# A change to a kernel

A Trainium2 kernel in raw Bass. Each change is traced through the code before it is run; then its result is given, and at the end why.

## The inputs

From the reference program:

~~~python
kernel_name = 'mk_conv_attn_hybrid_d2_conv_nhwc768_r4_b21587'
~~~

The reference program's inputs, by name, type and shape:

~~~text
x: float32 [16, 16, 16, 192]
L0_conv_W1: float32 [48, 192]
L0_conv_b1: float32 [48]
L0_conv_W2: float32 [192, 48]
L0_conv_b2: float32 [192]
L1_attn_Wq: float32 [192, 192]
L1_attn_bq: float32 [192]
L1_attn_Wk: float32 [192, 16]
L1_attn_bk: float32 [16]
L1_attn_Wv: float32 [192, 16]
L1_attn_bv: float32 [16]
L1_ffn_gate_w: float32 [8, 192]
L1_ffn_gate_bank: float32 [8, 192, 384]
L1_ffn_up_bank: float32 [8, 192, 384]
L1_ffn_down_bank: float32 [8, 384, 192]
~~~

## The kernel

This version passes the check below. Parts that the changes do not touch are left out, as marked.

~~~python
from contextlib import ExitStack
import concourse.bass as bass
from concourse import mybir
F32 = mybir.dt.float32
F32R = mybir.dt.float32r
I32 = mybir.dt.int32
ALU = mybir.AluOpType
ACT = mybir.ActivationFunctionType
AX = mybir.AxisListType
P = 128
IMAGES, SIDE, C = 16, 16, 192
SEQ = SIDE * SIDE
TOKENS = IMAGES * SEQ
DH = 48
DP = 64
# ... lines 16 to 22 stand in the diff
QUADS = TILES // QT
HT, HR = 2, 4
LAG = 3
LAG_OUT = LAG + 1
RING = 2
XR = 12
AHEAD = 7
AT_ONCE = 3
YR = XR
SR = PADS = 4
TILES_USED = 2 * TOKENS // P + EXPERTS - 1
TILES_MAX = -(-TILES_USED // XR) * XR
GC = C + CB
ROW = GC + 8
EARLY = (QUADS - 2) * QT
EPS = 1e-5
SCALE = HD ** -0.5
def quad(i, s):
    return RING * i + s
def turned(i, r):
    return i + r // RING, r % RING
def made(n):
    return n + 1 + RING
def freed(n):
    return n + 1
def bcast(ap, axis, n):
    v = ap.unsqueeze(axis)
    shape = list(v.shape)
    shape[axis] = n
    return v.broadcast_to(shape)
def program(nc, x, xT, w1, w2, lowpass, wqkv, cos, sin, gate, wgu, down, tri, ident, iotas, ytab, out):
# ... lines 54 to 56 left out
    with ExitStack() as whole:
        def keep(name, shape, dt=F32):
            return whole.enter_context(nc.sbuf_tensor(name, shape, dt))
        wa_hi = keep("wa_hi", [P, EXPERTS, 2 * HID], F32R)
        wa_lo = keep("wa_lo", [P, EXPERTS, 2 * HID], F32R)
        wb_hi = keep("wb_hi", [P, EXPERTS, 2 * HID], F32R)
        wb_lo = keep("wb_lo", [P, EXPERTS, 2 * HID], F32R)
        wd = keep("wd", [P, EXPERTS, 3, 2, C], F32R)
# ... lines 65 to 68 left out
        xs = keep("xs", [P, TILES, C])
        shift, rstd = keep("shift", [P, TILES]), keep("rstd", [P, TILES])
        lg = keep("lg", [P, TILES, EXPERTS])
        wqa, wqb = keep("wqa", [P, QW]), keep("wqb", [CB + 1, QW])
        gate_w = keep("gate_w", [P, 6 * EXPERTS])
        cos_t, sin_t = keep("cos_t", [P, QT, 24]), keep("sin_t", [P, QT, 24])
        tables = [(dst[:, 2 * h:2 * h + 2, :], src.rearrange("(h p) d -> p h d", p=P))
                  for dst, src in ((cos_t, cos), (sin_t, sin)) for h in range(2)]
        later = [(wqa[:], wqkv[0:P, :]), (wqb[:], wqkv[P:C + 1, :]), (gate_w[:], gate)] + tables
        down_in = whole.enter_context(nc.semaphore("down_in"))
        conv_phase(nc, xs, shift, rstd, x_tiles, xT, w1, w2, lowpass, wgu, wa_hi, wa_lo, wb_hi, wb_lo, ytab, eye, ident,
                   later, down, wd, down_in)
        scattered = [whole.enter_context(nc.semaphore(f"scattered{s}")) for s in range(SR)]
        with ExitStack() as middle:
            choice = [middle.enter_context(nc.sbuf_tensor(n, [P, TILES, EXPERTS], F32)) for n in ("pr", "m1", "m2", "both", "gates", "desc")]
            attention_phase(nc, xs, shift, rstd, eye, wqa, wqb, cos_t, sin_t, gate_w, rows, row_tiles, wd, down_in, lg, choice, iotas[1], out, wa_hi)
            routing_phase(nc, lg, choice, tri, iotas, row_tiles, idx_map, tile_exp, switch, out, scattered)
        expert_phase(nc, eye, rows, out, wa_hi, wa_lo, wb_hi, wb_lo, wd, idx_map, tile_exp, switch, scattered)
class Scope:
    def __init__(self, nc, stack, phase):
        self.nc, self.stack, self.phase = nc, stack, phase
    def sb(self, name, shape, dt=F32):
        return self.stack.enter_context(self.nc.sbuf_tensor(f"{self.phase}_{name}", shape, dt))
    def ps(self, name, shape):
        return self.stack.enter_context(self.nc.psum_tensor(f"{self.phase}_{name}", shape, F32))
    def sem(self, name):
        return self.stack.enter_context(self.nc.semaphore(f"{self.phase}_{name}"))
def conv_phase(nc, xs, shift, rstd, x_tiles, xT, w1, w2, lowpass, wgu, wa_hi, wa_lo, wb_hi, wb_lo, ytab, eye, ident,
               later, down, wd, down_in):
    with ExitStack() as stack:
        a = Scope(nc, stack, "conv")
        w1a, w1b = a.sb("w1a", [P, P]), a.sb("w1b", [CB + 1, P])
        w2s = a.sb("w2s", [P, C])
# ... lines 102 to 109 left out
        w2_hi, w2_lo = a.sb("w2_hi", [P, C], F32R), a.sb("w2_lo", [P, C], F32R)
# ... lines 111 to 132 left out
        with nc.Block() as block:
            @block.sync
            def _(sp):
                sp.wait_ge(wide, 2)
                sp.dma_start(w1a[:, 0:DH], w1[0:P, :]).then_inc(w1_in, 16)
                sp.dma_start(w1b[:, 0:DH], w1[P:C + 1, :]).then_inc(w1_in, 16)
                def load(i, s):
                    q = quad(i, s)
                    sp.wait_ge(w1_done, freed(q))
                    sp.dma_start(xta[:, s, :], xT[0:P, bass.ts(q, QT * P)]).then_inc(xt_in[s], 16)
                    sp.dma_start(xtb[0:CB, s, :], xT[P:C, bass.ts(q, QT * P)]).then_inc(xt_in[s], 16)
                def load_rows(i, s):
                    at = bass.ts(quad(i, s), QT)
                    sp.dma_start(xs[:, at, :], x_tiles[:, at, :]).then_inc(x_in[s], 16)
                def load_weights(i, s):
                    q = quad(i, s)
                    sp.wait_ge(lo_done, freed(q))
                    sp.wait_ge(lob_done, freed(q))
                    sp.dma_start(stage[:, s, 0], wgu[0:P, q, :]).then_inc(stage_in[s], 16)
                    for k in range(2):
                        sp.dma_start(stage[k * CB:(k + 1) * CB, s, 1], wgu[P:C, q, :]).then_inc(stage_in[s], 16)
# ... lines 154 to 164 left out
                with sp.Fori(1, QUADS // RING) as i:
                    for s in range(RING):
                        load(i, s)
                        load_rows(i, s)
                        load_weights(*turned(i, s - 1))
                load_weights(QUADS // RING - 1, 1)
                for dst, src in later:
                    sp.dma_start(dst, src).then_inc(later_in, 16)
                for e in range(EXPERTS):
                    sp.dma_start(wd[:, e, :, 1, :].bitcast(F32),
                                 down[e].rearrange("(k p) c -> p k c", p=P)).then_inc(down_in, 16)
                sp.wait_ge(later_in, 16 * len(later))
            @block.tensor
            def _(pe):
# ... lines 179 to 183 left out
                def in_product(i, s):
                    q = quad(i, s)
                    pe.wait_ge(xt_in[s], 32 * i + 32)
                    pe.wait_ge(gelu_done, freed(q))
                    for t in range(QT):
                        at = ps_w1[:, s, t * P:(t + 1) * P]
                        nc.tensor.matmul(at, xta[:, s, bass.ts(t, P)], w1a[:], start=True, stop=False)
                        last = nc.tensor.matmul(at, xtb[:, s, bass.ts(t, P)], w1b[:], start=False, stop=True)
                    last.then_inc(w1_done, 1)
                def lowpass_product(i, s):
                    q = quad(i, s)
                    pe.wait_ge(g_lo_done, made(q))
                    pe.wait_ge(abs_done, freed(q))
# ... lines 197 to 202 left out
                def out_product(i, s):
                    q = quad(i, s)
                    pe.wait_ge(yt_lo_done, made(q))
                    pe.wait_ge(added, freed(q))
                    for m in range(2):
                        for h in range(2):
                            at = ps_c[:, s, m, h * C:(h + 1) * C]
                            both = yt_hl[:, s, m, bass.ts(h, P)]
                            nc.tensor.matmul(at, both, w2_hi[:], start=True, stop=False)
                            last = nc.tensor.matmul(at, both, w2_lo[:], start=False, stop=True)
# ... lines 213 to 217 left out
                with pe.Fori(1, QUADS // RING) as i:
# ... lines 219 to 224 left out
                last = QUADS // RING - 1
# ... lines 226 to 229 left out
            def _(act):
# ... lines 231 to 235 left out
                nc.scalar.activation(lp_hi[:], lp[:], ACT.Copy)
                nc.scalar.activation(w2_hi[:], w2s[:], ACT.Copy).then_inc(const_hi_done, 1)
                def gelu(i, s):
                    q = quad(i, s)
                    act.wait_ge(w1_done, made(q))
                    act.wait_ge(fft_done, freed(q))
                    act.wait_ge(g_lo_done, freed(q))
# ... lines 243 to 246 left out
                    nc.scalar.activation(g_hi[:, s], g[:, s], ACT.Copy).then_inc(gelu_done, 1)
                def magnitude(i, s):
                    q = quad(i, s)
                    act.wait_ge(fft_done, made(q))
                    act.wait_ge(w2_done, freed(q))
                    act.wait_ge(yt_lo_done, freed(q))
                    nc.scalar.activation(yt[:, s, :], ps_f[:, s, 0:SEQ], ACT.Abs, bias=y_bias[:, 0:1])
                    for m in range(2):
                        b = slice(DP * m, DP * (m + 1))
                        ins = nc.scalar.activation(yt_hl[b, s, m, :], ps_f[b, s, 0:SEQ], ACT.Abs, bias=y_bias[b, 0:1])
                    ins.then_inc(abs_done, 1)
                def split(i, s):
                    act.wait_ge(stage_in[s], 48 * i + 48)
                    nc.scalar.activation(wa_hi[:, quad(i, s), :], stage[:, s, 0], ACT.Copy)
                    nc.scalar.activation(wb_hi[:, quad(i, s), :], stage[:, s, 1], ACT.Copy).then_inc(hi_done, 1)
# ... lines 262 to 264 left out
                split(0, 0)
                with act.Fori(1, QUADS // RING) as i:
                    gelu(i, 0)
                    magnitude(i - 1, 1)
                    split(i - 1, 1)
                    gelu(i, 1)
                    magnitude(i, 0)
                    split(i, 0)
                last = QUADS // RING - 1
                magnitude(last, 1)
                split(last, 1)
            @block.gpsimd
            def _(pool):
# ... lines 278 to 285 left out
                def split(i, s):
                    q = quad(i, s)
                    pool.wait_ge(hi_done, made(q))
                    pool.sem_inc(pool_turn, 1)
                    nc.gpsimd.tensor_tensor(wa_lo[:, q, :], stage[:, s, 0], wa_hi[:, q, :].bitcast(F32),
                                            ALU.subtract).then_inc(lo_done, 1)
                def deviation(i, s):
                    row_deviation(nc, pool, quad(i, s), s, mv, vtmp, minus, half, shift, rstd, mv_done, eps_done,
                                  pow_done, mean_done, dev_done, pool_turn)
                split(0, 0)
                with pool.Fori(1, QUADS // RING) as i:
                    split(i - 1, 1)
                    deviation(i - 1, 0)
                    split(i, 0)
                    deviation(i - 1, 1)
                last = QUADS // RING - 1
                split(last, 1)
# ... lines 303 to 305 left out
            def _(dve):
# ... lines 307 to 316 left out
                def finish(i, s):
                    q = quad(i, s)
                    dve.wait_ge(x_in[s], 16 * i + 16)
                    dve.wait_ge(w2_done, made(q))
                    for m in range(2):
                        at = xs[:, bass.ts(2 * q + m, 2), :]
                        ins = nc.vector.tensor_tensor(
                            at, ps_c[:, s, m, 0:2 * C].rearrange("p (h c) -> p h c", h=2), at, ALU.add)
                    ins.then_inc(added, 1)
# ... lines 326 to 330 left out
                def g_low(i, s):
                    q = quad(i, s)
                    dve.wait_ge(gelu_done, made(q))
                    dve.wait_ge(fft_done, freed(q))
                    nc.vector.tensor_tensor(g_lo[:, s], g[:, s], g_hi[:, s].bitcast(F32),
                                            ALU.subtract).then_inc(g_lo_done, 1)
                def yt_low(i, s):
                    q = quad(i, s)
                    dve.wait_ge(abs_done, made(q))
                    dve.wait_ge(w2_done, freed(q))
                    for m in range(2):
                        b, o = slice(DP * m, DP * (m + 1)), slice(DP * (1 - m), DP * (2 - m))
                        ins = nc.vector.tensor_tensor(yt_hl[o, s, m, :], yt[b, s], yt_hl[b, s, m, :].bitcast(F32),
                                                      ALU.subtract)
                    ins.then_inc(yt_lo_done, 1)
                def split(i, s):
                    q = quad(i, s)
                    dve.wait_ge(hi_done, made(q))
                    nc.vector.tensor_tensor(wb_lo[:, q, :], stage[:, s, 1], wb_hi[:, q, :].bitcast(F32),
                                            ALU.subtract).then_inc(lob_done, 1)
# ... lines 351 to 353 left out
                split(0, 0)
                with dve.Fori(1, QUADS // RING) as i:
# ... lines 356 to 358 left out
                    split(i - 1, 1)
# ... lines 360 to 362 left out
                    split(i, 0)
                last = QUADS // RING - 1
# ... lines 365 to 367 left out
                split(last, 1)
def row_statistics(nc, dve, q, s, xs, stats, mv, written, stats_done, mv_done, pow_done, mean_done, dve_turn):
    dve.wait_ge(written, made(q))
    dve.sem_inc(dve_turn, 1)
    for t in range(QT):
        ins = nc.vector.bn_stats(stats[:, s, t, :], xs[:, QT * q + t, :])
    ins.then_inc(stats_done, 1)
    dve.wait_ge(stats_done, made(q))
    dve.wait_ge(pow_done, freed(q))
    dve.wait_ge(mean_done, freed(q))
    dve.sem_inc(dve_turn, 1)
    for t in range(QT):
        ins = nc.vector.bn_aggr(mv[:, s, t, :], stats[:, s, t, :])
    ins.then_inc(mv_done, 1)
def row_deviation(nc, pool, q, s, mv, vtmp, minus, half, shift, rstd, mv_done, eps_done, pow_done, mean_done,
# ... lines 383 to 385 left out
    nc.gpsimd.tensor_scalar(vtmp[:, s, :], mv[:, s, :, 1], EPS, None, ALU.add).then_inc(eps_done, 1)
    nc.gpsimd.tensor_scalar(minus[:, s, :], mv[:, s, :, 0], -1.0, None, ALU.mult).then_inc(mean_done, 1)
    pool.wait_ge(eps_done, made(q))
    pool.sem_inc(pool_turn, 1)
    nc.gpsimd.tensor_tensor(rstd[:, bass.ts(q, QT)], vtmp[:, s, :], half[:, 0:1].broadcast_to([P, QT]),
# ... lines 391 to 394 left out
    nc.gpsimd.tensor_tensor(shift[:, bass.ts(q, QT)], minus[:, s, :], rstd[:, bass.ts(q, QT)],
                            ALU.mult).then_inc(dev_done, 1)
def normalise(nc, q, xs, shift, rstd, dst):
    for t in range(QT):
        at = QT * q + t
        ins = nc.vector.tensor_scalar(dst[:, t, :], xs[:, at, :], rstd[:, bass.ds(at, 1)],
                                      shift[:, bass.ds(at, 1)], ALU.mult, ALU.add)
    return ins
def normalise_on_scalar(nc, q, xs, shift, rstd, dst):
    for t in range(QT):
        at = QT * q + t
        ins = nc.scalar.activation(dst[:, t, :], xs[:, at, :], ACT.Identity, bias=shift[:, bass.ds(at, 1)],
                                   scale=rstd[:, bass.ds(at, 1)])
    return ins
def transposes(nc, src, eye, bank_a, bank_b):
    for t in range(QT):
        nc.tensor.transpose(bank_a[:, bass.ts(t, P)], src[:, t, 0:P], eye[:])
        ins = nc.tensor.transpose(bank_b[0:CB, bass.ts(t, P)], src[:, t, P:C], eye[:])
    return ins
def attention_phase(nc, xs, shift, rstd, eye, wqa, wqb, cos_t, sin_t, gate_w, rows, row_tiles, wd, down_in, lg, choice, desc_table, out, wa_hi):
    pr, desc = choice[0], choice[5]
    with ExitStack() as stack:
        a = Scope(nc, stack, "attn")
# ... lines 418 to 424 stand in the diff
        score, diff = a.sb("score", [P, RING, QT * HEADS]), a.sb("diff", [P, RING, QT * HEADS])
        ex, den = a.sb("ex", [P, RING, QT * HEADS]), a.sb("den", [P, RING, QT * HEADS])
        rec, wt = a.sb("rec", [P, RING, QT * HEADS]), a.sb("wt", [P, RING, QT * HEADS])
        stats, mv = a.sb("stats", [P, RING, QT, 6]), a.sb("mv", [P, RING, QT, 2])
        vtmp, half = a.sb("vtmp", [P, RING, QT]), a.sb("half", [P, 1])
        minus = a.sb("minus", [P, RING, QT])
        zero = a.sb("zero", [P, ROW])
# ... lines 432 to 441 stand in the diff
        pv_done, res_done = a.sem("pv_done"), a.sem("res_done")
        stats_done, mv_done = a.sem("stats_done"), a.sem("mv_done")
        eps_done, pow_done, mean_done = (a.sem(n) for n in ("eps_done", "pow_done", "mean_done"))
        dev_done = a.sem("dev_done")
        hi_done, pool_turn, dve_turn = a.sem("hi_done"), a.sem("pool_turn"), a.sem("dve_turn")
        desc_in, early_chain = a.sem("desc_in"), a.sem("early_chain")
        early_less, early_ex, early_chosen, early_gates = (a.sem(n) for n in ("early_less", "early_ex", "early_chosen", "early_gates"))
        xr_done, rtr_done, rev_done = a.sem("xr_done"), a.sem("rtr_done"), a.sem("rev_done")
        rows_out = [a.sem(f"rows_out{s}") for s in range(RING)]
        base_out = [a.sem(f"base_out{s}") for s in range(RING)]
        out_tiles = out[0:TOKENS, :].rearrange("(t p) c -> p t c", p=P)
        last = QUADS // RING - 1
        with nc.Block() as block:
            @block.sync
            def _(sp):
# ... lines 457 to 461 left out
                def store(i, s):
                    q = quad(i, s)
                    sp.wait_ge(xr_done, made(q))
                    sp.dma_start(row_tiles[:, bass.ts(q, QT), 0:C], xr[:, s]).then_inc(rows_out[s], 16)
                    sp.dma_start(row_tiles[:, bass.ts(q, QT), C:GC], xr[:, s, :, P:C]).then_inc(rows_out[s], 16)
                    sp.wait_ge(res_done, made(q))
                    sp.dma_start(out_tiles[:, bass.ts(q, QT), :], xs[:, bass.ts(q, QT), :]).then_inc(base_out[s], 16)
                with sp.Fori(0, QUADS // RING) as i:
                    for s in range(RING):
                        store(i, s)
                sp.wait_ge(stored, 16)
                for s in range(RING):
                    sp.wait_ge(rows_out[s], 32 * (QUADS // RING + 1))
# ... lines 475 to 483 stand in the diff
                def turn(i, s):
                    q = quad(i, s)
# ... lines 486 to 539 stand in the diff
                    q = quad(i, s)
# ... lines 541 to 559 stand in the diff
                    nc.scalar.activation(ex[:, s], diff[:, s], ACT.Exp, scale=SCALE).then_inc(ex_done, 1)
                def split(e):
                    nc.scalar.activation(wd[:, e, :, 0, :], wd[:, e, :, 1, :].bitcast(F32), ACT.Copy).then_inc(hi_done, 1)
                def norm_route(i, s):
                    q = quad(i, s)
                    act.wait_ge(rows_out[s], 32 * i + 32)
# ... lines 566 to 587 stand in the diff
            @block.gpsimd
            def _(pool):
                for c in (pow_done, eps_done, mean_done, dev_done, kk_done, pv_done):
                    pool.sem_inc(c, RING)
                nc.gpsimd.memset(zero[:], 0.0).then_inc(filled, 1)
                nc.gpsimd.memset(half[:], -0.5).then_inc(filled, 1)
                pool.wait_ge(filled, 2)
                nc.gpsimd.memset(xb[CB:CB + 1, :, :], 1.0).then_inc(bias_row, 1)
# ... lines 596 to 606 stand in the diff
                    nc.gpsimd.tensor_tensor(kc[:], kr[:, :, 0:HD], cos_t[:, :, 0:HD], ALU.mult)
                    nc.gpsimd.tensor_tensor(kd[:], kr[:, :, 8:8 + HD], sin_t[:, :, 0:HD], ALU.mult).then_inc(rope_step, 1)
                    pool.wait_ge(rope_step, 3 * q + 3)
                    nc.gpsimd.tensor_tensor(kk[:, s], kc[:], kd[:], ALU.subtract).then_inc(kk_done, 1)
                def split(e):
                    pool.wait_ge(hi_done, e + 1)
                    pool.sem_inc(pool_turn, 1)
                    low = wd[:, e, :, 1, :]
                    nc.gpsimd.tensor_tensor(low, low.bitcast(F32), wd[:, e, :, 0, :].bitcast(F32), ALU.subtract)
# ... lines 616 to 633 stand in the diff
                    if n + 1 < QUADS:
                        rotate_key(*turned(0, n + 1))
# ... lines 636 to 643 stand in the diff
                for c in (xn_done, prod_done, score_done, diff_done, den_done, rec_done, wt_done, res_done,
                          stats_done, mv_done):
                    dve.sem_inc(c, RING)
                def norm(i, s):
                    q = quad(i, s)
                    dve.wait_ge(tr_done, freed(q))
# ... lines 650 to 660 stand in the diff
                    nc.vector.tensor_reduce(score[:, s], prod[:].rearrange("p t h d -> p (t h) d"), AX.X,
                                            ALU.add).then_inc(score_done, 1)
                    dve.wait_ge(score_done, made(q))
                    nc.vector.tensor_tensor(diff[:, s], score[:, s], score[:, s], ALU.subtract).then_inc(diff_done, 1)
                def weights(i, s):
                    q = quad(i, s)
                    dve.wait_ge(ex_done, made(q))
                    nc.vector.tensor_scalar(den[:, s], ex[:, s], float(HEADS), None, ALU.mult).then_inc(den_done, 1)
                    dve.wait_ge(den_done, made(q))
                    nc.vector.reciprocal(rec[:, s], den[:, s]).then_inc(rec_done, 1)
                    dve.wait_ge(rec_done, made(q))
                    dve.wait_ge(pv_done, freed(q))
                    nc.vector.tensor_tensor(wt[:, s], den[:, s], rec[:, s], ALU.mult).then_inc(wt_done, 1)
                def residual(i, s):
# ... lines 675 to 681 stand in the diff
                for n in range(RING):
                    norm(1, n)
                    scores(0, n)
                    if n:
                        residual(0, n - 1)
                    weights(0, n)
                with dve.Fori(1, last) as i:
                    for s in range(RING):
                        norm(i + 1, s)
                        scores(i, s)
                        residual(i - 1 + s, 1 - s)
                        weights(i, s)
                for s in range(RING):
                    scores(last, s)
                    residual(last - 1 + s, 1 - s)
                    weights(last, s)
                residual(last, 1)
                steps = [0]
                def then(ins):
                    ins.then_inc(early_chain, 1)
# ... lines 702 to 708 stand in the diff
                work.append(free[:, 2 * n:2 * n + 12 * EARLY].rearrange("p (k t) -> p k t", k=12))
                choose_experts(nc, dve, then, lg, choice, work, slice(0, EARLY), early_less, early_ex, early_chosen, early_gates)
def choose_experts(nc, dve, then, lg, choice, work, at, diff_done, ex_done, chosen, gates_done):
    pr, m1, m2, both, gates, desc = choice
    tmp, tmp2, red = work
    tt2, ts = nc.vector.tensor_tensor, nc.vector.tensor_scalar
    def reduce(dst, src, op):
        then(nc.vector.tensor_reduce(dst, src, AX.X, op))
    def over(ap):
        return bcast(ap, 2, EXPERTS)
    mx, sm, rs, p1, f1, p2, f2, dn, rd, g1, g2 = (red[:, k, :] for k in range(11))
    reduce(mx, lg[:, at], ALU.max)
    tt2(lg[:, at], lg[:, at], over(mx), ALU.subtract).then_inc(diff_done, 1)
    dve.wait_ge(ex_done, 1)
    reduce(sm, pr[:, at], ALU.add)
    then(nc.vector.reciprocal(rs, sm))
    then(tt2(pr[:, at], pr[:, at], over(rs), ALU.mult))
    reduce(p1, pr[:, at], ALU.max)
    then(tt2(tmp[:], pr[:, at], over(p1), ALU.is_equal))
    then(tt2(tmp2[:], tmp[:], desc[:, at], ALU.mult))
    reduce(f1, tmp2[:], ALU.max)
    then(tt2(m1[:, at], desc[:, at], over(f1), ALU.is_equal))
    then(nc.vector.scalar_tensor_tensor(out=tmp[:], in0=m1[:, at], scalar=-2.0, in1=pr[:, at],
                                        op0=ALU.mult, op1=ALU.add))
    reduce(p2, tmp[:], ALU.max)
    then(tt2(tmp2[:], tmp[:], over(p2), ALU.is_equal))
    then(tt2(tmp[:], tmp2[:], desc[:, at], ALU.mult))
    reduce(f2, tmp[:], ALU.max)
    then(tt2(m2[:, at], desc[:, at], over(f2), ALU.is_equal))
    tt2(both[:, at], m1[:, at], m2[:, at], ALU.add).then_inc(chosen, 1)
    then(tt2(dn, p1, p2, ALU.add))
    then(ts(dn, dn, 1e-8, None, ALU.add))
    then(nc.vector.reciprocal(rd, dn))
    tt2(g1, p1, rd, ALU.mult)
    then(tt2(g2, p2, rd, ALU.mult))
    tt2(tmp[:], m1[:, at], over(g1), ALU.mult)
    then(tt2(tmp2[:], m2[:, at], over(g2), ALU.mult))
    tt2(gates[:, at], tmp[:], tmp2[:], ALU.add).then_inc(gates_done, 1)
def routing_phase(nc, lg, choice, tri, iotas, row_tiles, idx_map, tile_exp, switch, out, scattered):
    E, T = EXPERTS, TILES
    pr, m1, m2, both, gates, desc = choice
    with ExitStack() as stack:
        a = Scope(nc, stack, "route")
        trit = a.sb("trit", [P, P])
        ones, zero = a.sb("ones", [P, P]), a.sb("zero", [P, C])
# ... lines 754 to 759 left out
        base = lg
# ... lines 761 to 775 left out
        diff_done, ex_done = a.sem("diff_done"), a.sem("ex_done")
# ... lines 777 to 780 left out
        with nc.Block() as block:
# ... lines 782 to 799 left out
            def _(act):
                act.wait_ge(diff_done, 1)
                nc.scalar.activation(pr[:, EARLY:T], lg[:, EARLY:T], ACT.Exp).then_inc(ex_done, 1)
                act.wait_ge(consts_in, 16 * len(consts))
                def token_at(i, s):
                    q = HR * i + s
                    act.wait_ge(hot_done, q + 1)
                    for k in range(2):
                        for t in range(HT):
                            ins = nc.scalar.activation(hot_a[:, s, k, t, :], hot_j[:, s, k, t, :], ACT.Copy,
                                                       scale=idp[:, k, bass.ds(HT * q + t, 1)])
                    ins.then_inc(hot_a_done, 1)
# ... lines 812 to 815 left out
            def _(pe):
# ... lines 817 to 820 left out
                flat = both[:].rearrange("p t e -> p (t e)")
                nc.tensor.matmul(ps_p[:, 0:T * E], trit[:], flat, start=True, stop=True)
                nc.tensor.matmul(ps_t[:, 0:T * E], ones[:], flat, start=True, stop=True).then_inc(counted, 1)
                for q in range(TILES // HT):
                    s = q % HR
                    pe.wait_ge(hot_a_done, q + 1)
                    for k in range(2):
                        for t in range(HT):
                            ins = nc.tensor.matmul(ps_m[:, 0:TILES_MAX], hot_b[:, s, k, t, :], hot_a[:, s, k, t, :],
                                                   start=(q + k + t == 0), stop=(q + k + t == TILES // HT - 1 + HT))
                    ins.then_inc(map_done, 1)
            @block.vector
            def _(dve):
                count = [0]
                def then(ins):
                    ins.then_inc(chain, 1)
                    count[0] += 1
                    dve.wait_ge(chain, count[0])
                tt2, ts = nc.vector.tensor_tensor, nc.vector.tensor_scalar
                def reduce(dst, src, op):
                    then(nc.vector.tensor_reduce(dst, src, AX.X, op))
                choose_experts(nc, dve, then, lg, choice, [v[:, EARLY:T] for v in (tmp, tmp2)] + [red[:, :, EARLY:T]],
                               slice(EARLY, T), diff_done, ex_done, chosen, gates_done)
# ... lines 844 to 847 left out
                then(nc.vector.tensor_tensor_scan(inc[:].rearrange(flat), first[:].rearrange(flat),
                                                  tot[:].rearrange(flat), 0.0, ALU.mult, ALU.add))
                then(ts(ce[:], inc[:, :, T - 1], float(P - 1), None, ALU.add))
                tt2(tot[:], inc[:], tot[:], ALU.subtract)
                then(nc.vector.tensor_copy(cei[:], ce[:]))
                then(ts(cei[:], cei[:], 7, None, ALU.arith_shift_right))
                then(nc.vector.tensor_copy(ce[:], cei[:]))
                then(nc.vector.tensor_tensor_scan(cum[:], ones[:, 0:E], ce[:], 0.0, ALU.mult, ALU.add))
                then(tt2(start[:], cum[:], ce[:], ALU.subtract))
                stt = nc.vector.scalar_tensor_tensor
                then(stt(out=tot[:], in0=bcast(start[:], 2, T), scalar=float(P), in1=tot[:], op0=ALU.mult, op1=ALU.add))
                then(tt2(base[:], ps_p[:, 0:T * E].rearrange("p (t e) -> p t e", e=E),
                         tot[:].rearrange("p e t -> p t e"), ALU.add))
                tt2(tmp[:], m1[:], base[:], ALU.mult)
                then(tt2(tmp2[:], m2[:], base[:], ALU.mult))
                nc.vector.tensor_reduce(pos[:, 0, :], tmp[:], AX.X, ALU.add)
                reduce(pos[:, 1, :], tmp2[:], ALU.add)
                then(nc.vector.tensor_copy(posi[:], pos[:]))
                ts(keyi[:, 0], posi[:], 7, None, ALU.arith_shift_right)
                then(ts(keyi[:, 1], posi[:], P - 1, None, ALU.bitwise_and))
                then(nc.vector.tensor_copy(keyb[:], keyi[:]))
                def hot(i, s):
                    q = HR * i + s
                    dve.wait_ge(map_done, q + 1)
                    keys = keyb[:, :, :, bass.ts(q, HT)]
                    tt2(hot_b[:, s], bcast(bcast(io[:], 1, HT), 1, 2), bcast(keys[:, 1], 3, P), ALU.is_equal)
                    tt2(hot_j[:, s], bcast(bcast(io[:, 0:TILES_MAX], 1, HT), 1, 2), bcast(keys[:, 0], 3, TILES_MAX),
# ... lines 875 to 878 left out
                then(tt2(ge[:], bcast(io[:, 0:TILES_MAX], 2, E), bcast(cum[:], 1, TILES_MAX), ALU.is_ge))
                reduce(e_j[:], ge[:], ALU.add)
                ts(tile_exp[:], e_j[:], float(E - 1), None, ALU.min)
                tt2(e_d[:, 1:TILES_MAX], e_j[:, 1:TILES_MAX], e_j[:, 0:TILES_MAX - 1], ALU.not_equal)
                then(nc.vector.memset(e_d[:, 0:1], 0.0))
                ts(switch[:], e_d[:], 16.0, None, ALU.mult)
                dve.wait_ge(map_done, TILES // HT + HR)
                then(nc.vector.tensor_copy(slot_v[:], ps_m[:, 0:TILES_MAX]))
                ts(slot_t[:], slot_v[:], 0.0, no_row[:, 0:1], ALU.is_equal, ALU.mult)
                then(stt(out=slot_0[:], in0=slot_v[:], scalar=0.0, in1=no_place[:], op0=ALU.is_equal, op1=ALU.mult))
                stt(out=idx_map[:, :, 0], in0=slot_v[:], scalar=-1.0, in1=slot_t[:], op0=ALU.add, op1=ALU.add)
                stt(out=idx_map[:, :, 1], in0=slot_v[:], scalar=-1.0, in1=slot_0[:], op0=ALU.add, op1=ALU.add)
def expert_phase(nc, eye, rows, out, wa_hi, wa_lo, wb_hi, wb_lo, wd, idx_map, tile_exp, switch, scattered):
    with ExitStack() as stack:
# ... lines 893 to 898 left out
        yy, y = a.sb("yy", [P, RING, 2, C]), a.sb("y", [P, YR, C])
# ... lines 900 to 912 left out
        with nc.Block() as block:
            @block.gpsimd
            def _(pool):
                def gather(j):
                    slot = j % XR
                    nc.gpsimd.indirect_dma_start(
                        xt[:, slot, :], None, rows.ap(),
                        bass.IndirectOffsetOnAxis(ap=idx_map[:, j, 0:1], axis=0)).then_inc(gathered[slot], 16)
                def scatter(j):
                    pool.wait_ge(y_done, made(j))
                    pool.wait_ge(clear, j + 1)
                    nc.gpsimd.indirect_dma_start(
                        out, bass.IndirectOffsetOnAxis(ap=idx_map[:, j, 1:2], axis=0),
                        y[:, j % YR, :], None, compute_op=ALU.add).then_inc(scattered[j % SR], 16)
# ... lines 927 to 935 left out
            def _(pe):
                for c in (xt_done, gate_done, up_done, ht_done, y_mm):
                    pe.sem_inc(c, RING)
                def expert(i, r):
                    return pe.value_load(tile_exp[0:1, bass.ds(XR * i + r, 1)]) % EXPERTS
# ... lines 941 to 945 left out
                def product(r, e, dst, col, done):
                    s = r % RING
                    at = dst[:, s, 0:HID]
                    w = bass.ds(col, HID)
# ... lines 950 to 955 left out
                def turn_h(i, r):
# ... lines 957 to 959 left out
                    for k in range(3):
                        ins = nc.tensor.transpose(ps_h[:, bass.ts(k, P)], hid[:, s, bass.ts(k, P)], eye[:])
                    ins.then_inc(ht_done, 1)
                def down_product(r, e):
                    s = r % RING
                    both, first = ps_y[:, s, 0:2 * C], ps_y[:, s, 0:C]
                    for k in range(3):
                        hi, lo = h_hi[:, s, bass.ts(k, P)], h_lo[:, s, bass.ts(k, P)]
                        halves = wd[:, bass.ds(e, 1), k].rearrange("p e h c -> p (e h c)")
                        high = wd[:, bass.ds(e, 1), k, 0].rearrange("p e c -> p (e c)")
                        if k == 2:
                            nc.tensor.matmul(first, lo, high, start=False, stop=False)
                        ins = nc.tensor.matmul(both, hi, halves, start=(k == 0), stop=(k == 2))
                        if k < 2:
                            nc.tensor.matmul(first, lo, high, start=False, stop=False)
                    ins.then_inc(y_mm, 1)
# ... lines 976 to 994 left out
                def keep_busy(n):
                    for _ in range(n):
                        nc.tensor.matmul(ps_g[:, 0, 0:HID], wa_hi[:, 0, 0:P], wa_hi[:, 0, 0:HID], start=True, stop=True)
                keep_busy(11)
                turn_x(0, 0)
                keep_busy(4)
# ... lines 1001 to 1016 left out
            def _(act):
                for c in (x_hi_done, silu_done, h_hi_done, weighed):
                    act.sem_inc(c, RING)
                def x_high(i, r):
                    j, s = XR * i + r, r % RING
                    act.wait_ge(xt_done, made(j))
                    nc.scalar.activation(x_hi[:, s, :], ps_x[:, 0:2 * P], ACT.Copy).then_inc(x_hi_done, 1)
# ... lines 1024 to 1027 left out
                def h_high(i, r):
                    j, s = XR * i + r, r % RING
                    act.wait_ge(ht_done, made(j))
                    nc.scalar.activation(h_hi[:, s, :], ps_h[:, 0:HID], ACT.Copy).then_inc(h_hi_done, 1)
                def weigh(i, r):
                    j, slot, s = XR * i + r, r % XR, r % RING
                    e = act.value_load(tile_exp[0:1, bass.ds(j, 1)]) % EXPERTS
                    act.wait_ge(y_mm, made(j))
                    nc.scalar.activation(yy[:, s].rearrange("p h c -> p (h c)"), ps_y[:, s, 0:2 * C], ACT.Copy,
                                         scale=xt[:, slot, bass.ds(GC + e, 1)]).then_inc(weighed, 1)
# ... lines 1038 to 1065 left out
            def _(dve):
# ... lines 1067 to 1072 left out
                nc.vector.tensor_tensor(may_meet[:, 1:TILES_MAX], above[:, 1:TILES_MAX],
                                        switch[0:1, 1:TILES_MAX], ALU.mult).then_inc(meet_done, 1)
# ... lines 1075 to 1081 left out
                def hidden(i, r):
# ... lines 1083 to 1085 left out
                    nc.vector.tensor_tensor(hid[:, s, :], ps_u[:, s, 0:HID], sg[:, s, :], ALU.mult).then_inc(hid_done, 1)
# ... lines 1087 to 1091 left out
                def add_parts(i, r, wait=True):
# ... lines 1093 to 1096 left out
                    nc.vector.tensor_tensor(y[:, r % YR, :], yy[:, s, 0], yy[:, s, 1], ALU.add).then_inc(y_done, 1)
# ... lines 1098 to 1140 left out
def kernel(**inputs):
# ... lines 1142 to 1147 left out
    x = get["x"].reshape(TOKENS, C)
# ... lines 1149 to 1154 left out
    inv = (1.0 / 10000.0 ** (np.arange(0, HD, 2, dtype=f) / f(HD))).astype(f)
# ... lines 1156 to 1160 left out
    iotas = [
        rep(np.arange(P)),
        rep(np.tile(EXPERTS - np.arange(EXPERTS), TILES)),
        rep(np.tile((np.arange(TILES) > 0), EXPERTS)),
# ... lines 1165 to 1174 left out
    gate_w = get["L1_ffn_gate_w"].T
# ... lines 1176 to 1203 left out
~~~

## The check

Each version is built for the chip and then run in the instruction-level simulator with its race detector on. The run must end, and the outputs must be finite and agree with the reference within bounds. A version can fail by a data race, a semaphore race, a deadlock, NaN or inf, wrong values, a read of memory that it has not written, or a refusal by the build. The simulator fills memory that was never written with NaN and refuses most reads of bytes that still belong to an earlier tile. The race detector takes semaphore waits and drains, with what follows from them, as order. Queue order serves between TensorE's matmuls and transposes, except in the row-tile case below; on another engine it does not order a compute instruction's write after an earlier compute instruction's read, whatever the distance. It also counts as data races, when nothing orders them, two engines on one PSUM bank and 32-partition quadrant, reads included; two matmuls from different row tiles of one tiling mode into one bank and quadrant; and two Pool instructions in which different Q7 cores both read or both write the same 16 partitions, the cores being counted from each operand's start partition. A wait on an engine's compute instruction covers its earlier compute instructions. Most reads of SBUF or PSUM bytes last written under another tensor's name are refused, padding included.

## Change 1, to the kernel above

~~~diff
--- before.py
+++ after.py
@@ -16,7 +16,6 @@
 CB = C - P
 HEADS, HD = 12, 16
 QW = C + 3 * HD
-KC, VC = C, C + 2 * HD
 EXPERTS, HID = 8, 384
 TILES = TOKENS // P
 QT = 4
@@ -418,7 +417,7 @@
         xn, xr = a.sb("xn", [P, RING, QT, C]), a.sb("xr", [P, RING, QT, C])
         xa, xb = a.sb("xa", [P, RING, QT * P]), a.sb("xb", [CB + 1, RING, QT * P])
         ra = a.sb("ra", [P, 6 * P])
-        qkv = a.sb("qkv", [P, RING, QT, QW])
+        kv, pv = a.sb("kv", [P, RING, QT, QW - C]), a.sb("pv", [P, QT, C])
         ka, kb, kr = a.sb("ka", [P, QT, 24]), a.sb("kb", [P, QT, 24]), a.sb("kr", [P, QT, 24])
         kc, kd, kk = a.sb("kc", [P, QT, HD]), a.sb("kd", [P, QT, HD]), a.sb("kk", [P, RING, QT, HD])
         prod = a.sb("prod", [P, QT, HEADS, HD])
@@ -432,10 +431,10 @@
         ps_a, ps_b = a.ps("ps_a", [P, 512]), a.ps("ps_b", [CB, 512])
         ps_ra, ps_rb = a.ps("ps_ra", [P, 512]), a.ps("ps_rb", [P, 512])
         ps_q = a.ps("ps_q", [P, RING, 2, 512])
-        ps_lg = slice(2 * QW, 2 * QW + QT * EXPERTS)
         stored, filled, bias_row = a.sem("stored"), a.sem("filled"), a.sem("bias_row")
         xn_done, tr_done, ev_done = a.sem("xn_done"), a.sem("tr_done"), a.sem("ev_done")
-        qkv_done, cp_done, kk_done = a.sem("qkv_done"), a.sem("cp_done"), a.sem("kk_done")
+        proj_done, kv_done, kk_done = a.sem("proj_done"), a.sem("kv_done"), a.sem("kk_done")
+        lg_mm_done, lg_done = a.sem("lg_mm_done"), a.sem("lg_done")
         rope_step = a.sem("rope_step")
         prod_done, score_done, diff_done = a.sem("prod_done"), a.sem("score_done"), a.sem("diff_done")
         ex_done, den_done, rec_done, wt_done = a.sem("ex_done"), a.sem("den_done"), a.sem("rec_done"), a.sem("wt_done")
@@ -475,9 +474,8 @@
                     sp.wait_ge(base_out[s], 16 * (QUADS // RING))
             @block.tensor
             def _(pe):
-                pe.sem_inc(tr_done, RING)
-                pe.sem_inc(rtr_done, RING)
-                pe.sem_inc(qkv_done, RING)
+                for c in (tr_done, rtr_done, proj_done, lg_mm_done):
+                    pe.sem_inc(c, RING)
                 def keep_busy(bank, n):
                     for _ in range(n):
                         nc.tensor.matmul(bank[:, 0:HID], wa_hi[:, 0, 0:P], wa_hi[:, 0, 0:HID], start=True, stop=True)
@@ -486,54 +484,56 @@
                     pe.wait_ge(xn_done, made(q))
                     pe.wait_ge(ev_done, q + RING)
                     transposes(nc, xn[:, s], eye, ps_a, ps_b).then_inc(tr_done, 1)
+                def project(i, s):
+                    q = quad(i, s)
+                    pe.wait_ge(prod_done, freed(q))
+                    pe.wait_ge(kv_done, freed(q))
+                    pe.wait_ge(ev_done, made(q))
+                    for t in range(QT):
+                        at = ps_q[:, s, t // 2, (t % 2) * QW:(t % 2 + 1) * QW]
+                        nc.tensor.matmul(at, xa[:, s, bass.ts(t, P)], wqa[:], start=True, stop=False)
+                        ins = nc.tensor.matmul(at, xb[:, s, bass.ts(t, P)], wqb[:], start=False, stop=True)
+                    ins.then_inc(proj_done, 1)
                 def turn_route(i, s):
                     q = quad(i, s)
                     pe.wait_ge(rev_done, q + RING)
-                    keep_busy(ps_ra, 5)
+                    pe.wait_ge(lg_done, q + RING)
                     pe.wait_ge(xr_done, made(q))
                     flat = xr[:, s].rearrange("p t c -> p (t c)")
                     for k in range(6):
                         bank = ps_ra[:, bass.ts(k, P)] if k < 4 else ps_rb[:, bass.ts(k - 4, P)]
                         ins = nc.tensor.transpose(bank, flat[:, bass.ts(k, P)], eye[:])
                     ins.then_inc(rtr_done, 1)
-                def products(i, s, project=True, route=True):
-                    q = quad(i, s)
-                    pe.wait_ge(cp_done, freed(q))
-                    if project:
-                        keep_busy(ps_q[:, s, 0], 5)
-                        pe.wait_ge(ev_done, made(q))
-                        for t in range(QT):
-                            at = ps_q[:, s, t // 2, (t % 2) * QW:(t % 2 + 1) * QW]
-                            nc.tensor.matmul(at, xa[:, s, bass.ts(t, P)], wqa[:], start=True, stop=False)
-                            ins = nc.tensor.matmul(at, xb[:, s, bass.ts(t, P)], wqb[:], start=False, stop=True)
-                    if route:
-                        pe.wait_ge(rev_done, made(q - LAG_OUT))
-                        for h in range(2):
-                            pair = ps_q[:, s, 0, bass.ds(ps_lg.start + 2 * h * EXPERTS, 2 * EXPERTS)]
-                            for k in range(3):
-                                ins = nc.tensor.matmul(pair, ra[:, bass.ts(3 * h + k, P)], gate_w[:, bass.ts(k, 2 * EXPERTS)],
-                                                       start=(k == 0), stop=(k == 2))
-                    ins.then_inc(qkv_done, 1)
+                def logits(i, s):
+                    q = quad(i, s)
+                    pe.wait_ge(rev_done, made(q))
+                    for h in range(2):
+                        pair = ps_rb[:, bass.ds(2 * P + 2 * h * EXPERTS, 2 * EXPERTS)]
+                        for k in range(3):
+                            ins = nc.tensor.matmul(pair, ra[:, bass.ts(3 * h + k, P)], gate_w[:, bass.ts(k, 2 * EXPERTS)],
+                                                   start=(k == 0), stop=(k == 2))
+                    ins.then_inc(lg_mm_done, 1)
                 keep_busy(ps_ra, 8)
                 turn(0, 0)
                 pe.wait_ge(bias_row, 1)
+                keep_busy(ps_ra, 5)
                 for n in range(QUADS + LAG_OUT):
-                    products(*turned(0, n), project=n < QUADS, route=n >= LAG_OUT)
+                    if n < QUADS:
+                        project(*turned(0, n))
                     if n + 1 < QUADS:
                         turn(*turned(0, n + 1))
+                    if n >= LAG_OUT:
+                        logits(*turned(0, n - LAG_OUT))
                     if 0 <= n - LAG < QUADS:
                         turn_route(*turned(0, n - LAG))
             @block.scalar
             def _(act):
-                act.sem_inc(ev_done, RING)
-                act.sem_inc(xr_done, RING)
-                act.sem_inc(rev_done, RING)
-                act.sem_inc(cp_done, RING)
-                act.sem_inc(ex_done, RING)
+                for c in (ev_done, xr_done, rev_done, kv_done, lg_done, ex_done):
+                    act.sem_inc(c, RING)
                 def out_of_psum(i, s):
                     q = quad(i, s)
                     act.wait_ge(tr_done, made(q))
-                    act.wait_ge(qkv_done, freed(q))
+                    act.wait_ge(proj_done, freed(q))
                     nc.scalar.activation(xa[:, s, :], ps_a[:], ACT.Copy)
                     nc.scalar.activation(xb[0:CB, s, :], ps_b[:], ACT.Copy).then_inc(ev_done, 1)
                 def route_out_of_psum(i, s):
@@ -541,19 +541,20 @@
                     act.wait_ge(rtr_done, made(q))
                     nc.scalar.activation(ra[:, 0:4 * P], ps_ra[:], ACT.Copy)
                     nc.scalar.activation(ra[:, 4 * P:6 * P], ps_rb[:, 0:2 * P], ACT.Copy).then_inc(rev_done, 1)
-                def copy_products(i, s, project=True, route=True):
-                    q = quad(i, s)
-                    act.wait_ge(qkv_done, made(q))
-                    if project:
-                        act.wait_ge(prod_done, freed(q))
-                        act.wait_ge(res_done, freed(q))
-                        for h in range(2):
-                            ins = nc.scalar.activation(qkv[:, s, 2 * h:2 * h + 2, :],
-                                                       ps_q[:, s, h, 0:2 * QW].rearrange("p (t c) -> p t c", t=2), ACT.Copy)
-                    if route:
-                        ins = nc.scalar.activation(lg[:, bass.ts(q - LAG_OUT, QT), :],
-                                                   ps_q[:, s, 0, ps_lg].rearrange("p (t e) -> p t e", t=QT), ACT.Copy)
-                    ins.then_inc(cp_done, 1)
+                def copy_key_value(i, s):
+                    q = quad(i, s)
+                    act.wait_ge(proj_done, made(q))
+                    act.wait_ge(pv_done, freed(q))
+                    for h in range(2):
+                        ins = nc.scalar.activation(kv[:, s, 2 * h:2 * h + 2, :],
+                                                   ps_q[:, s, h, 0:2 * QW].rearrange("p (t c) -> p t c", t=2)[:, :, C:QW], ACT.Copy)
+                    ins.then_inc(kv_done, 1)
+                def copy_logits(i, s):
+                    q = quad(i, s)
+                    act.wait_ge(lg_mm_done, made(q))
+                    nc.scalar.activation(lg[:, bass.ts(q, QT), :],
+                                         ps_rb[:, bass.ds(2 * P, QT * EXPERTS)].rearrange("p (t e) -> p t e", t=QT),
+                                         ACT.Copy).then_inc(lg_done, 1)
                 def exponential(i, s):
                     q = quad(i, s)
                     act.wait_ge(diff_done, made(q))
@@ -566,22 +567,27 @@
                     act.wait_ge(rtr_done, freed(q))
                     act.wait_ge(dev_done, made(q))
                     normalise_on_scalar(nc, q, xs, shift, rstd, xr[:, s]).then_inc(xr_done, 1)
+                act.wait_ge(down_in, 16 * EXPERTS)
+                for e in range(2):
+                    split(e)
                 out_of_psum(0, 0)
-                act.wait_ge(down_in, 16 * EXPERTS)
-                for e in range(EXPERTS):
+                for e in range(2, 4):
                     split(e)
                 for n in range(QUADS + LAG_OUT):
-                    copy_products(*turned(0, n), project=n < QUADS, route=n >= LAG_OUT)
-                    if LAG <= n < QUADS:
-                        norm_route(*turned(0, n - LAG))
+                    if n < QUADS:
+                        copy_key_value(*turned(0, n))
                     if n + 1 < QUADS:
                         out_of_psum(*turned(0, n + 1))
+                    if n >= LAG_OUT:
+                        copy_logits(*turned(0, n - LAG_OUT))
                     if 0 <= n - LAG < QUADS:
                         route_out_of_psum(*turned(0, n - LAG))
                     if n < QUADS:
                         exponential(*turned(0, n))
-                    if QUADS - 1 <= n < QUADS + RING:
+                    if 0 <= n - RING < QUADS:
                         norm_route(*turned(0, n - RING))
+                    if n < 4:
+                        split(4 + n)
                     if n == EARLY // QT + LAG_OUT - 1:
                         act.wait_ge(early_less, 1)
                         nc.scalar.activation(pr[:, 0:EARLY], lg[:, 0:EARLY], ACT.Exp).then_inc(early_ex, 1)
@@ -596,11 +602,11 @@
                 pool.wait_ge(bias_row, 1)
                 def rotate_key(i, s):
                     q = quad(i, s)
-                    pool.wait_ge(cp_done, made(q))
+                    pool.wait_ge(kv_done, made(q))
                     pool.wait_ge(prod_done, freed(q))
                     pool.sem_inc(pool_turn, 1)
-                    nc.gpsimd.tensor_tensor(ka[:], qkv[:, s, :, KC:KC + 24], cos_t[:], ALU.mult)
-                    nc.gpsimd.tensor_tensor(kb[:], qkv[:, s, :, KC + 8:KC + 32], sin_t[:], ALU.mult).then_inc(rope_step, 1)
+                    nc.gpsimd.tensor_tensor(ka[:], kv[:, s, :, 0:24], cos_t[:], ALU.mult)
+                    nc.gpsimd.tensor_tensor(kb[:], kv[:, s, :, 8:32], sin_t[:], ALU.mult).then_inc(rope_step, 1)
                     pool.wait_ge(rope_step, 3 * q + 1)
                     nc.gpsimd.tensor_tensor(kr[:], ka[:], kb[:], ALU.add).then_inc(rope_step, 1)
                     pool.wait_ge(rope_step, 3 * q + 2)
@@ -616,18 +622,19 @@
                 def weigh_value(i, s):
                     q = quad(i, s)
                     pool.wait_ge(wt_done, made(q))
+                    pool.wait_ge(res_done, q + RING)
                     pool.sem_inc(pool_turn, 1)
                     w = wt[:, s].rearrange("p (t h) -> p t h", t=QT)
                     for h in range(2):
                         t = slice(2 * h, 2 * h + 2)
-                        ins = nc.gpsimd.tensor_tensor(qkv[:, s, t, 0:C].rearrange("p t (h d) -> p t h d", h=HEADS),
+                        ins = nc.gpsimd.tensor_tensor(pv[:, t, :].rearrange("p t (h d) -> p t h d", h=HEADS),
                                                       bcast(w[:, t, :], 3, HD),
-                                                      bcast(qkv[:, s, t, VC:VC + HD], 2, HEADS), ALU.mult)
+                                                      bcast(kv[:, s, t, 2 * HD:3 * HD], 2, HEADS), ALU.mult)
                     ins.then_inc(pv_done, 1)
                 def deviation(i, s):
                     row_deviation(nc, pool, quad(i, s), s, mv, vtmp, minus, half, shift, rstd, mv_done, eps_done,
                                   pow_done, mean_done, dev_done, pool_turn)
-                for e in range(EXPERTS - 3):
+                for e in range(3):
                     split(e)
                 rotate_key(0, 0)
                 for n in range(QUADS):
@@ -636,8 +643,8 @@
                     weigh_value(*turned(0, n))
                     if n:
                         deviation(*turned(0, n - 1))
-                    if n < 3:
-                        split(EXPERTS - 3 + n)
+                    if n < EXPERTS - 3:
+                        split(3 + n)
                 deviation(last, 1)
             @block.vector
             def _(dve):
@@ -650,11 +657,13 @@
                     normalise(nc, q, xs, shift, rstd, xn[:, s]).then_inc(xn_done, 1)
                 def scores(i, s):
                     q = quad(i, s)
+                    dve.wait_ge(proj_done, made(q))
                     dve.wait_ge(kk_done, made(q))
                     for h in range(2):
                         t = slice(2 * h, 2 * h + 2)
+                        both = ps_q[:, s, h, 0:2 * QW].rearrange("p (t c) -> p t c", t=2)
                         ins = nc.vector.tensor_tensor(
-                            prod[:, t], qkv[:, s, t, 0:C].rearrange("p t (h d) -> p t h d", h=HEADS),
+                            prod[:, t], both[:, :, 0:C].rearrange("p t (h d) -> p t h d", h=HEADS),
                             bcast(kk[:, s, t, :], 2, HEADS), ALU.mult)
                     ins.then_inc(prod_done, 1)
                     dve.wait_ge(prod_done, made(q))
@@ -675,7 +684,7 @@
                     q = quad(i, s)
                     dve.wait_ge(pv_done, made(q))
                     at = xs[:, bass.ts(q, QT), :]
-                    nc.vector.tensor_tensor(at, at, qkv[:, s, :, 0:C], ALU.add).then_inc(res_done, 1)
+                    nc.vector.tensor_tensor(at, at, pv[:], ALU.add).then_inc(res_done, 1)
                     row_statistics(nc, dve, q, s, xs, stats, mv, res_done, stats_done, mv_done, pow_done, mean_done, dve_turn)
                 norm(0, 0)
                 norm(0, 1)
@@ -702,7 +711,7 @@
                     steps[0] += 1
                     dve.wait_ge(early_chain, steps[0])
                 dve.wait_ge(desc_in, 16)
-                dve.wait_ge(cp_done, made(EARLY // QT + LAG_OUT - 1))
+                dve.wait_ge(lg_done, made(EARLY // QT - 1))
                 n = EARLY * EXPERTS
                 free = prod[:].rearrange("p t h d -> p (t h d)")
                 work = [free[:, k * n:k * n + n].rearrange("p (t e) -> p t e", e=EXPERTS) for k in range(2)]
~~~

### Trace

1. The hunks in order:
   - Constants: `KC, VC` go.
   - Buffers: `qkv` becomes `kv` [P,2,4,48] plus a single `pv` [P,4,192].
   - Semaphores: `qkv_done` and `cp_done` go, and so does the slice `ps_lg`. `proj_done`, `kv_done`, `lg_mm_done` and `lg_done` come.
   - PE: `products` splits into `project` (ps_q) and `logits` (now `ps_rb` columns 256:288). `turn_route` gains a `lg_done` wait and loses its `keep_busy`. The loop is reordered.
   - ACT: `copy_key_value` and `copy_logits` replace `copy_products`. `norm_route` moves to lag 2 throughout. The `split` calls are spread out.
   - Pool: reads `kv`, writes `pv`, waits on `res_done`. The splits are redistributed.
   - DVE: `scores` reads `ps_q` directly, `residual` reads `pv`, and the early choice waits on `lg_done`.

2. Constants: TILES=32, QUADS=8, `last`=3, EARLY=24. Counters start at 2, so `made(q)`=q+3 means items 0..q are finished, `freed(q)`=q+1 means 0..q-2, and q+RING means 0..q-1. The new initial increments are `(tr_done, rtr_done, proj_done, lg_mm_done)` on PE and `(ev_done, xr_done, rev_done, kv_done, lg_done, ex_done)` on ACT. Each has one producing engine, the one that seeds it. `pv_done` stays seeded on Pool, and `prod_done` and `res_done` on DVE. No counter lacks a seed or has two producers.

3. Shapes and space. `kv` is 1536 bytes and `pv` 3072, against 7680 for `qkv`, so space shrinks. `ps_q[:, s, h, 0:480]` viewed with t=2 has c=240, and `[:, :, C:QW]` gives 48 columns, the width of `kv`. Key reads 0:24 and 8:32 match the old C and C+8. Value 32:48 matches VC. `pv[:]` is [P,4,192], as is `at` in `residual`. Logits occupy columns 256:272 and 272:288 of a 512-column bank.

4. Can project(q+2) overwrite ps_q[s] while it is read? It waits `prod_done >= freed(q+2)`=q+3, so scores(q) is finished, and `kv_done >= q+3`, so the copy is finished. For q=0 both waits are 3. For project(7) both are 8, covering item 5. The two readers hold.

5. Do ACT and DVE read one ps_q bank together? The Trainium skill's PSUM page counts two reading engines on one bank and quadrant as a collision. `scores(q)` waits `kk_done, made(q)`. That increment follows `rotate_key(q)`, which waits `kv_done, made(q)`, set by the second ACT copy. DVE therefore starts after ACT. ACT's next read of that slot needs project(q+2), which needs prod(q). Items q and q+1 use different banks. The bare `proj_done` wait would not separate them, but the `kk_done` wait does.

6. Operand legality: `scores` has one PSUM input and one SBUF input on Vector, fp32, with the same four-dimensional form as before. Pool touches `kv`, `wt` and `pv`, all in SBUF.

7. The shared bank `ps_rb`. turn_route(q) transposes into 0:256 and route_out_of_psum(q) reads them. logits(q) waits `rev_done, made(q)`, so that read has ended. turn_route(q+1) waits `lg_done >= q+3`, so copy_logits(q) has ended. Does `start=True` on h=1 destroy h=0? It clears bits over the bank, not data, and h=0 already has its three products. No group interleaves with another. Accumulation is sound.

8. Is `ra` overwritten too soon? route_out_of_psum(q+1) waits `rtr_done` of q+1, which is issued after logits(q), itself proved complete by the `lg_done` wait. Closed. The extra `keep_busy(ps_ra, 5)` runs before any ACT read of `ps_ra`, and turn_route(0) overwrites it afterwards in TensorE order.

9. `kv` reuse: copy_key_value(q+2) waits `pv_done >= q+3`, so weigh_value(q) is finished. rotate_key(q) came earlier on Pool, covered by that increment. The lost `prod_done` and `res_done` waits protected the query and residual parts, which are no longer in this buffer.

10. `pv` has one slot. weigh_value(q) waits `res_done >= q+2`, meaning residual(q-1) has read it. residual(q) waits `pv_done, made(q)`, covering both half writes. For q=0 the wait is 2, the seed. For q=7 it is 9, items 0..6.

11. Does that wait form a ring? DVE runs scores(q), residual(q-1), weights(q). residual(q-1) needs pv(q-1), which needs res(q-2) and wt(q-1), both from the previous DVE turn. Pool does rotate_key(q) before weigh_value(q-1), so scores(q) is not held. No cycle.

12. `xa`/`xb`: out_of_psum(q) waits `proj_done, freed(q)`, and project(q-2) is the sole reader of the slot. The `bias_row` wait still precedes project(0). Holds.

13. ACT order at a middle trip n=5: copy kv 5, out_of_psum 6, copy_logits 1, route_out 2, exponential 5, norm_route 3. PE n=5: project 5, turn 6, logits 1 (rev 1 from ACT n=4), turn_route 2 (lg 1 from ACT n=5 just before, xr 2 from ACT n=4). norm_route(3) needs dev 3, which Pool issues in its trip 4 after weigh_value(4). That needs ex 4, from ACT n=4. It also needs `rtr_done >= 4`, i.e. turn_route(1), PE n=4. The rows store only needs xr 1. No cycle.

14. Tail. ACT n=8 runs norm_route(6) and n=9 norm_route(7), whose dev 7 comes from Pool's final deviation. PE n=9 turn_route(6) needs lg 5 (ACT n=9, before route_out 6). PE n=10 needs xr 7 from ACT n=9 and lg 6 from ACT n=10. n=11 finishes logits 7.

15. The early choice. DVE waits `lg_done >= made(5)`=8, reached by copy_logits(5) at ACT n=9. ACT waits `early_less` at the end of n = 6+4-1 = 9, after that copy. The work needs norm_route(7), earlier in ACT n=9, but DVE's residual(7) does not depend on `early_less`. Tiles 0:24 are disjoint from later copies at 24:32. The reused `prod` needs 384+288=672 of 768 columns. No deadlock or overlap.

16. Splits. ACT order is 0,1, out_of_psum(0), 2,3, then 4+n for n=0..3: all eight. Pool does 0..2, then 3+n for n=0..4: all eight. Pool trip 0 needs split 3, already before ACT's loop. Pool trip 4 needs split 7, from ACT n=3. `down_in` was issued in the conv phase, so waiting first delays but does not block. Counts agree.

17. `xr`: norm_route(q) still waits `rows_out[s] >= 32*i+32` and `rtr_done, freed(q)`, so the DMA and the transposes have released the slot. Lines 457-461 are left out. The final `32 * (QUADS // RING + 1)` agrees with one initial 32 per slot.

18. Forecast: no fault stands. The riskiest new access is Vector reading `ps_q` beside ScalarE, closed by `pool.wait_ge(kv_done, made(q))` feeding `kk_done`. The shared `ps_rb` bank is closed by `pe.wait_ge(lg_done, q + RING)`. The version is expected to pass.

Verdict before the run: it passes the check (chance of passing: 90 in 100).

### Result

The version passed the check. It also gave the right result on a Trainium2 chip.

## Why change 1 passed

A near version failed with a data race:

~~~text
PsumBankConflict: PSUM bank conflict (core 0): Activation READ(attn_ps_rb) and the earlier PE WRITE(attn_ps_rb) both use PSUM bank 3, partitions 0-31, and nothing orders them: the earlier instruction is PE instruction #295 and engine Activation is only synchronized with PE instructions through #289.
Prior Instruction I-1108 :  PE Matmult out=[dt.float32@attn_ps_rb_set+272:[[512, 128], [1, 16]]] in=[dt.float32@gate_w_set+32:[[48, 128], [1, 16]], dt.float32@attn_ra_set+640:[[1536, 128], [1, 128]]] start_tensor_calc=False stop_tensor_calc=True tile_size=(128, 128) tile_position=(0, 0)  update:S[attn_lg_mm_done]++1
[cut]
~~~

From that version to this one (the hunks that bear on the fault; 4 others are left out):

~~~diff
--- before.py
+++ after.py
@@ -499,4 +498,5 @@
                     q = quad(i, s)
                     pe.wait_ge(rev_done, q + RING)
+                    pe.wait_ge(lg_done, q + RING)
                     pe.wait_ge(xr_done, made(q))
                     flat = xr[:, s].rearrange("p t c -> p (t c)")
@@ -524,8 +523,8 @@
                     if n + 1 < QUADS:
                         turn(*turned(0, n + 1))
+                    if n >= LAG_OUT:
+                        logits(*turned(0, n - LAG_OUT))
                     if 0 <= n - LAG < QUADS:
                         turn_route(*turned(0, n - LAG))
-                    if n >= LAG_OUT:
-                        logits(*turned(0, n - LAG_OUT))
             @block.scalar
             def _(act):
@@ -541,7 +540,6 @@
                     q = quad(i, s)
                     act.wait_ge(rtr_done, made(q))
-                    act.wait_ge(lg_mm_done, freed(q))
-                    nc.scalar.activation(ra[:, s, 0:4 * P], ps_ra[:], ACT.Copy)
-                    nc.scalar.activation(ra[:, s, 4 * P:6 * P], ps_rb[:, 0:2 * P], ACT.Copy).then_inc(rev_done, 1)
+                    nc.scalar.activation(ra[:, 0:4 * P], ps_ra[:], ACT.Copy)
+                    nc.scalar.activation(ra[:, 4 * P:6 * P], ps_rb[:, 0:2 * P], ACT.Copy).then_inc(rev_done, 1)
                 def copy_key_value(i, s):
                     q = quad(i, s)
@@ -581,10 +579,10 @@
                     if n + 1 < QUADS:
                         out_of_psum(*turned(0, n + 1))
+                    if n >= LAG_OUT:
+                        copy_logits(*turned(0, n - LAG_OUT))
                     if 0 <= n - LAG < QUADS:
                         route_out_of_psum(*turned(0, n - LAG))
                     if n < QUADS:
                         exponential(*turned(0, n))
-                    if n >= LAG_OUT:
-                        copy_logits(*turned(0, n - LAG_OUT))
                     if 0 <= n - RING < QUADS:
                         norm_route(*turned(0, n - RING))
~~~

The easiest break is bank `ps_rb`, which holds route transposes in columns 0:256 and logits from column 256. The rule, in the check text and the Trainium skill's PSUM page, is per bank and quadrant, so disjoint columns do not help.

The near version issued `turn_route(q+1)`, then `logits(q)`. `route_out_of_psum(q+1)` waited for `rtr_done, made(q+1)`, and its `lg_mm_done, freed(q+1)` covers only logits 0..q-1. So logits(q) could write while ScalarE read. The message agrees: PE #295 is the last of six logits matmuls (`+272`, `attn_lg_mm_done`), and Activation is synchronised through #289, the instruction just before those six, likely the last route transpose. The ACT read is likely route_out_of_psum's copy of `ps_rb`; the message names only the tensor.

Here `logits` precedes `turn_route`, so `rtr_done` for q+1 also covers logits(q). logits(q+1) in turn waits for `rev_done, made(q+1)`. The added `pe.wait_ge(lg_done, q + RING)` keeps the next transposes off copy_logits(q). Moving `copy_logits` ahead of `route_out_of_psum` on ACT lets that wait be met. What dropping only that wait would do is not run.

The trace in hindsight. Steps 7 and 8 decided it. Step 8 states the order the near version lacked: turn_route(q+1) is "issued after logits(q)", so `rtr_done` covers both; it applied this to `ra`, and the same order protects `ps_rb`. Step 13 is false in "The rows store only needs xr 1": the in-order sync code also passes `sp.wait_ge(res_done, made(q))` of store(0), value 3, before store(1). That wait is met early and makes no cycle. Step 17 rests on left-out lines 457-461 for the initial 32 per slot. The pass settles that seed and the absence of a cycle among lags, splits and the early choice, and the chip run gave the right result too.

To carry over. When a change puts two products in one PSUM bank, check for each engine's read that its awaited semaphore also covers the latest TensorE write to the other columns, and that the next TensorE write waits for that read.
